# A change to a kernel

A Trainium2 kernel in Tile. Each change is traced through the code before it is run; then its result is given, and at the end why.

## The inputs

From the reference program:

~~~python
kernel_name = 'mk_cond_resid_d2_seqx_r2_08221c'
_drawn_inputs = setup_inputs
def setup_inputs(seed: int=0):
    np.random.seed(seed)
    _w = jnp.asarray
    def _rec_inputs():
        import jax
        import jax.numpy as jnp
        _rk = jax.random.key(seed)
        x = -0.0003929 + 0.9999 * jax.random.normal(jax.random.fold_in(_rk, 1), (4, 1024, 1024), jnp.float32)
        _lenS = 1024 - jax.random.randint(jax.random.fold_in(_rk, 7), (4,), 0, max(1, 1024 // 4) + 1, jnp.int32)
        _lenS2 = 1024 - jax.random.randint(jax.random.fold_in(_rk, 8), (4,), 0, max(1, 1024 // 4) + 1, jnp.int32)
        cond_2048 = 0.00782532 + 1.00527 * jax.random.normal(jax.random.fold_in(_rk, 11), (4, 1024), jnp.float32)
        return (x, cond_2048)
    x, cond_2048 = _rec_inputs()
    def _L0_cond_setup():
        import jax, jax.numpy as jnp
        import numpy as np
        HEADS = 16
        EPS = 1e-06
        def _rms_norm(x, g):
            xf = x.astype(jnp.float32)
            y = xf * jax.lax.rsqrt(jnp.mean(xf * xf, axis=-1, keepdims=True) + EPS)
            return y.astype(x.dtype) * g
        key = jax.random.key(seed)
        ks = jax.random.split(key, 6)
        b, n, dim, emb_dim = (4, 1024, 1024, 1024)
        d_head = dim // HEADS
        return {'x': jax.random.normal(ks[0], (b, n, dim), jnp.float32), 'emb': jax.random.normal(ks[1], (b, 1, emb_dim), jnp.float32), 'W_emb': jax.random.normal(ks[2], (emb_dim, 2 * dim), jnp.float32) * emb_dim ** (-0.5), 'b_emb': jnp.zeros((2 * dim,), jnp.float32), 'g_norm': jnp.ones((dim,), jnp.float32), 'W_qkv': jax.random.normal(ks[3], (dim, 3 * dim), jnp.float32) * dim ** (-0.5), 'g_q': jnp.ones((d_head,), jnp.float32), 'g_k': jnp.ones((d_head,), jnp.float32), 'W_out': jax.random.normal(ks[4], (dim, dim), jnp.float32) * dim ** (-0.5)}
    _L0_cond_all = _L0_cond_setup()
    _L0_cond_in = {k: v for k, v in _L0_cond_all.items() if k in ('W_emb', 'b_emb', 'g_norm', 'W_qkv', 'g_q', 'g_k', 'W_out')}
    del _L0_cond_all
    def _L1_cond_setup():
        import jax, jax.numpy as jnp
        import numpy as np
        key = jax.random.key(seed)
        k1, k2, k3 = jax.random.split(key, 3)
        B, L, D, K = (4, 2048, 1024, 4)
        x = jax.random.normal(k1, (B, L, D), dtype=jnp.float32)
        w = jax.random.normal(k2, (K, 1, D), dtype=jnp.float32) * 0.1
        b = jax.random.normal(k3, (D,), dtype=jnp.float32) * 0.1
        return {'x': x, 'w': w, 'b': b}
    _L1_cond_all = _L1_cond_setup()
    _L1_cond_in = {k: v for k, v in _L1_cond_all.items() if k in ('b',)}
    del _L1_cond_all
    return {'x': x, 'cond_2048': cond_2048, 'L0_cond_W_emb': _L0_cond_in['W_emb'], 'L0_cond_b_emb': _L0_cond_in['b_emb'], 'L0_cond_g_norm': _L0_cond_in['g_norm'], 'L0_cond_W_qkv': _L0_cond_in['W_qkv'], 'L0_cond_g_q': _L0_cond_in['g_q'], 'L0_cond_g_k': _L0_cond_in['g_k'], 'L0_cond_W_out': _L0_cond_in['W_out'], 'L1_cond_b': _L1_cond_in['b']}
def setup_inputs(seed=0):
    import zlib
    import numpy as np
    out = dict(_drawn_inputs(seed))
    spreads = {'L0_cond_b_emb': (0.0, 0.1),
     'L0_cond_g_norm': (1.0, 0.578),
     'L0_cond_g_q': (1.0, 0.6),
     'L0_cond_g_k': (1.0, 0.6)}
    factors = {}
    for name, (base, spread) in spreads.items():
        noise = np.random.default_rng([zlib.crc32(name.encode()), seed]).standard_normal(out[name].shape)
        drawn = base * np.exp(spread * noise) if base else spread * noise
        out[name] = jnp.asarray(drawn.astype(out[name].dtype))
    for name, factor in factors.items():
        out[name] = (out[name] * factor).astype(out[name].dtype)
    return out
~~~

## The kernel

This version passes the check below.

~~~python
import math
from contextlib import ExitStack
from itertools import accumulate
import concourse.bass as bass
import concourse.tile as tile
from concourse import bass_isa, mybir
from concourse.masks import make_identity
from concourse._compat import with_exitstack
F32 = mybir.dt.float32
AF = mybir.ActivationFunctionType
ALU = mybir.AluOpType
AX = mybir.AxisListType
P = 128
HEADS = 16
EPS = 1e-06
@with_exitstack
def kernel_body(
    ctx: ExitStack,
    tc: tile.TileContext,
    x: bass.AP,
    cond: bass.AP,
    w_emb: bass.AP,
    b_emb: bass.AP,
    g_norm: bass.AP,
    w_qkv: bass.AP,
    g_q: bass.AP,
    g_k: bass.AP,
    w_out: bass.AP,
    conv_b: bass.AP,
    out: bass.AP,
):
    nc = tc.nc
    B, N, DIM = x.shape
    D = DIM // HEADS
    NJ = DIM // P
    NT = N // P
    HN = N // 2
    HT = NT // 2
    TAPS = cond.shape[0]
    PAD = TAPS - 1
    W3 = 3 * P
    KH = NJ // 2
    assert 2 * D == P and HN == 512 and B == TAPS
    const = ctx.enter_context(tc.tile_pool(name="const", bufs=1))
    wpool = ctx.enter_context(tc.tile_pool(name="wpool", bufs=1))
    apool = ctx.enter_context(tc.tile_pool(name="apool", bufs=1))
    small = ctx.enter_context(tc.tile_pool(name="small", bufs=2))
    ps_s = ctx.enter_context(tc.tile_pool(name="ps_s", bufs=2, space=bass.MemoryType.PSUM))
    ps_m = ctx.enter_context(tc.tile_pool(name="ps_m", bufs=3, space=bass.MemoryType.PSUM))
    ps_a = ctx.enter_context(tc.tile_pool(name="ps_a", bufs=1, space=bass.MemoryType.PSUM))
    engines = {
        mybir.EngineType.PE,
        mybir.EngineType.DVE,
        mybir.EngineType.Activation,
        mybir.EngineType.Pool,
    }
    ctx.enter_context(tc.manual_schedule(engines=engines))
    pending = []
    def defer(n, key, step):
        pending.append([n, key, step])
    def tick():
        for entry in pending:
            entry[0] -= 1
        for entry in [e for e in pending if e[0] <= 0]:
            pending.remove(entry)
            entry[2]()
    def need(*key):
        for entry in [e for e in pending if e[1] == key]:
            pending.remove(entry)
            entry[2]()
    turn = [0]
    def evacuate(dst, src):
        turn[0] ^= 1
        if turn[0]:
            nc.scalar.copy(dst, src)
        else:
            nc.vector.tensor_copy(dst, src)
    ident = const.tile([P, P], F32, name="ident")
    make_identity(nc, ident)
    ones = const.tile([P, D], F32, name="ones")
    nc.vector.memset(ones, 1.0)
    R_COND, R_G, R_CB, R_BE = 0, TAPS * NJ, (TAPS + 1) * NJ, (TAPS + 2) * NJ
    R_GQ = R_BE + 2 * NJ
    NR = R_GQ + 2
    rows = apool.tile([P, HN], F32, tag="junk", name="rows", bufs=1)[:NR, :P]
    nc.sync.dma_start(rows[R_COND:R_G, :], cond.rearrange("k (j p) -> (k j) p", p=P))
    nc.sync.dma_start(rows[R_G:R_CB, :], g_norm.rearrange("(j p) -> j p", p=P))
    nc.sync.dma_start(rows[R_CB:R_BE, :], conv_b.rearrange("(j p) -> j p", p=P))
    nc.sync.dma_start(rows[R_BE:R_GQ, :], b_emb.rearrange("(j p) -> j p", p=P))
    for i, g in enumerate((g_q, g_k)):
        for h in range(2):
            nc.sync.dma_start(rows[R_GQ + i : R_GQ + i + 1, h * D : (h + 1) * D], g.rearrange("(o d) -> o d", o=1))
    cols_ps = ps_m.tile([P, 512], F32, tag="m", name="cols_ps")
    nc.tensor.transpose(cols_ps[:, :NR], rows, ident[:NR, :NR])
    cols = const.tile([P, NR], F32, name="cols")
    nc.vector.tensor_copy(cols, cols_ps[:, :NR])
    condT = apool.tile([P, HN], F32, tag="rec", name="condT", bufs=1)
    condT = condT[:, : NJ * B].rearrange("p (j b) -> p j b", b=B)
    nc.vector.tensor_copy(condT, cols[:, R_COND:R_G].rearrange("p (b j) -> p j b", j=NJ))
    gqk = const.tile([P, 1], F32, name="gqk")
    nc.vector.scalar_tensor_tensor(
        gqk,
        cols[:, R_GQ : R_GQ + 1],
        1.0 / math.sqrt(D),
        cols[:, R_GQ + 1 : R_GQ + 2],
        ALU.mult,
        ALU.mult,
    )
    tap_self = const.tile([P, NJ], F32, name="tap_self")
    nc.vector.tensor_scalar_add(tap_self, cols[:, R_COND + PAD * NJ : R_G], 1.0)
    halo = const.tile([P, NJ, PAD], F32, name="halo")
    mod_sb = []
    for g in range(2):
        mod_ps = ps_s.tile([P, 2, HN], F32, tag="s", name=f"mod_ps_{g}")
        for k in range(NJ):
            we = apool.tile([P, 2, HN], F32, tag="sp", name=f"we_{g}_{k}", bufs=9)
            nc.sync.dma_start(
                we, w_emb[k * P : (k + 1) * P, g * DIM : (g + 1) * DIM].rearrange("p (h d) -> p h d", h=2)
            )
            for h in range(2):
                nc.tensor.matmul(
                    mod_ps[:B, h, :], condT[:, k, :], we[:, h, :], start=(k == 0), stop=(k == NJ - 1)
                )
        mod_sb.append(apool.tile([P, DIM], F32, tag=("mx", "sum")[g], name=f"mod_sb_{g}", bufs=1))
        evacuate(mod_sb[g][:B, :], mod_ps[:B].rearrange("p h d -> p (h d)"))
    modT_ps = ps_m.tile([P, 512], F32, tag="m", name="modT_ps")[:, : 2 * NJ * B]
    for c in range(2 * NJ):
        nc.tensor.transpose(
            modT_ps[:, c * B : (c + 1) * B], mod_sb[c // NJ][:B, c % NJ * P : (c % NJ + 1) * P], ident[:B, :B]
        )
    mod = const.tile([P, 2 * NJ, B], F32, name="mod")
    nc.vector.tensor_add(
        mod,
        modT_ps.rearrange("p (c b) -> p c b", b=B),
        cols[:, R_BE:R_GQ].unsqueeze(2).to_broadcast([P, 2 * NJ, B]),
    )
    gain = mod[:, :NJ, :]
    nc.vector.scalar_tensor_tensor(
        gain,
        mod[:, :NJ, :],
        1.0,
        cols[:, R_G:R_CB].unsqueeze(2).to_broadcast([P, NJ, B]),
        ALU.add,
        ALU.mult,
    )
    class Quarter:
        def __init__(self, b, q):
            self.b, self.q = b, q
        def load(self):
            b, q = self.b, self.q
            self.xt = {}
            for i in range(2):
                t0 = (2 * q + i) * P
                for g in range(2):
                    xt = apool.tile([P, HN], F32, tag="xt", name=f"xt_{b}_{q}_{i}_{g}", bufs=4)
                    nc.sync.dma_start(xt, x[b, t0 : t0 + P, g * HN : (g + 1) * HN])
                    self.xt[i, g] = xt
            defer(2, ("x", b, q), self.squares)
            defer(3, ("x", b, q), self.root)
            defer(4, ("x", b, q), self.scale)
        def squares(self):
            b, q = self.b, self.q
            self.ss = small.tile([P, 2, 2], F32, tag="ss", name=f"ss_{b}_{q}")
            for i in range(2):
                for g in range(2):
                    sq = apool.tile([P, HN], F32, tag="junk", name=f"xsq_{b}_{q}_{i}_{g}", bufs=1)
                    nc.scalar.activation(sq, self.xt[i, g], AF.Square, accum_out=self.ss[:, i, g : g + 1])
        def root(self):
            self.rn = small.tile([P, 2], F32, tag="rn", name=f"rn_{self.b}_{self.q}")
            nc.vector.tensor_add(self.rn, self.ss[:, :, 0], self.ss[:, :, 1])
            nc.vector.tensor_scalar(self.rn, self.rn, 1.0 / DIM, EPS, ALU.mult, ALU.add)
            nc.scalar.activation(self.rn, self.rn, AF.Sqrt)
        def scale(self):
            nc.vector.reciprocal(self.rn, self.rn)
            for i in range(2):
                for g in range(2):
                    nc.vector.tensor_scalar_mul(self.xt[i, g], self.xt[i, g], self.rn[:, i : i + 1])
        def chunks(self, g):
            b, q = self.b, self.q
            need("x", b, q)
            if g == 0:
                self.xnT = apool.tile([P, NJ, 2 * P], F32, tag="xnT", name=f"xnT_{b}_{q}", bufs=4)
            tp = ps_m.tile([P, 2, 2 * P], F32, tag="m", name=f"xtp_{b}_{q}_{g}")
            for jj in range(2):
                j = 2 * g + jj
                for i in range(2):
                    nc.tensor.transpose(
                        tp[:, jj, i * P : (i + 1) * P],
                        self.xt[i, j // KH][:, j % KH * P : (j % KH + 1) * P],
                        ident,
                    )
            for jj in range(2):
                j = 2 * g + jj
                dst = self.xnT[:, j, :]
                s, t = gain[:, j, b : b + 1], mod[:, NJ + j, b : b + 1]
                if jj:
                    nc.scalar.activation(dst, tp[:, jj, :], AF.Identity, bias=t, scale=s)
                else:
                    nc.vector.tensor_scalar(dst, tp[:, jj, :], s, t, ALU.mult, ALU.add)
    class Pair:
        def __init__(self, b, c):
            self.b, self.c = b, c
            self.qk = {}
        def load(self):
            b, c = self.b, self.c
            self.w = []
            for kh in range(2):
                w = wpool.tile([P, KH, W3], F32, tag="w", name=f"w_{b}_{c}_{kh}", bufs=3)
                for s in range(3):
                    col = s * DIM + c * P
                    nc.sync.dma_start(
                        w[:, :, s * P : (s + 1) * P],
                        w_qkv[kh * HN : (kh + 1) * HN, col : col + P].rearrange("(k p) d -> p k d", p=P),
                    )
                self.w.append(w)
        def begin(self):
            b, c = self.b, self.c
            self.v = apool.tile([P, NT, P], F32, tag="v", name=f"v_{b}_{c}", bufs=3)
            self.qT, self.kT = {}, {}
        def project(self, t, kh):
            b, c = self.b, self.c
            if kh == 0:
                self.pm = ps_m.tile([P, 512], F32, tag="m", name=f"pqkv_{b}_{c}_{t}")
            pm = self.pm
            for k in range(kh * KH, (kh + 1) * KH):
                nc.tensor.matmul(
                    pm[:, :W3],
                    quarters[b, t // 2].xnT[:, k, t % 2 * P : (t % 2 + 1) * P],
                    self.w[k // KH][:, k % KH, :],
                    start=(k == 0),
                    stop=(k == NJ - 1),
                )
            if kh == 0:
                return
            g = t // HT
            if t % HT == 0:
                self.qk[g] = apool.tile([P, HT, 2 * P], F32, tag="qk", name=f"qk_{b}_{c}_{g}", bufs=2)
            nc.scalar.copy(self.qk[g][:, t % HT, :], pm[:, : 2 * P])
            nc.vector.tensor_copy(self.v[:, t, :], pm[:, 2 * P : W3])
            if t % HT == HT - 1:
                for n, step in ((1, self.squares), (2, self.sums), (3, self.root), (4, self.scale)):
                    defer(n, ("qk", b, c, g), lambda step=step: step(g))
        def squares(self, g):
            qk = self.qk[g].rearrange("p t (h d) -> p (t h) d", d=D)
            self.sq = []
            for i in range(2):
                sq = apool.tile([P, 2 * HT, D], F32, tag="x", name=f"sq_{self.b}_{self.c}_{g}_{i}", bufs=6)
                nc.scalar.activation(sq, qk[:, 2 * HT * i : 2 * HT * (i + 1), :], AF.Square)
                self.sq.append(sq)
        def sums(self, g):
            self.ms = small.tile([P, 4 * HT], F32, tag="ms", name=f"ms_{self.b}_{self.c}_{g}")
            for i in range(2):
                nc.vector.tensor_reduce(self.ms[:, 2 * HT * i : 2 * HT * (i + 1)], self.sq[i], AX.X, ALU.add)
            nc.vector.tensor_scalar(self.ms, self.ms, 1.0 / D, EPS, ALU.mult, ALU.add)
        def root(self, g):
            nc.scalar.activation(self.ms, self.ms, AF.Sqrt)
        def scale(self, g):
            qk = self.qk[g].rearrange("p t (h d) -> p (t h) d", d=D)
            nc.vector.reciprocal(self.ms, self.ms)
            nc.vector.tensor_mul(qk, qk, self.ms.unsqueeze(2).to_broadcast([P, 4 * HT, D]))
        def transposes(self, g, s):
            b, c = self.b, self.c
            need("qk", b, c, g)
            tp = ps_m.tile([P, HN], F32, tag="m", name=f"qkt_{b}_{c}_{g}_{s}")
            for i in range(HT):
                nc.tensor.transpose(
                    tp[:, i * P : (i + 1) * P], self.qk[g][:, i, s * P : (s + 1) * P], ident
                )
            tag = ("qT", "kT")[s]
            dst = apool.tile([P, HN], F32, tag=tag, name=f"{tag}_{b}_{c}_{g}", bufs=3)
            if s:
                nc.vector.tensor_scalar_mul(dst, tp, gqk)
            else:
                nc.scalar.copy(dst, tp)
            (self.qT, self.kT)[s][g] = dst
    class Unit:
        def __init__(self, pr, half):
            self.pr, self.half = pr, half
            self.name = f"{pr.b}_{pr.c}_{half}"
            self.sp = []
        def scores(self, kts):
            pr = self.pr
            for kt in kts:
                ps = ps_s.tile([P, 2, HN], F32, tag="s", name=f"s_{self.name}_{kt}")
                for h in range(2):
                    nc.tensor.matmul(
                        ps[:, h, :],
                        pr.kT[kt // HT][h * D : (h + 1) * D, kt % HT * P : (kt % HT + 1) * P],
                        pr.qT[self.half][h * D : (h + 1) * D, :],
                        start=True,
                        stop=True,
                    )
                sp = apool.tile([P, 2, HN], F32, tag="sp", name=f"sp_{self.name}_{kt}", bufs=9)
                nc.scalar.copy(sp, ps)
                self.sp.append(sp)
                if kt:
                    defer(1, ("mx", self.name), lambda kt=kt: self.running(kt))
        def running(self, kt):
            if kt == 1:
                self.mx = apool.tile([P, 2, HN], F32, tag="mx", name=f"mx_{self.name}", bufs=1)
            nc.vector.tensor_max(self.mx, self.mx if kt > 1 else self.sp[0], self.sp[kt])
        def maximum(self):
            need("mx", self.name)
            self.mb = apool.tile([P, 2, HN], F32, tag="mb", name=f"mb_{self.name}", bufs=1)
            nc.gpsimd.partition_all_reduce(
                self.mb.rearrange("p h q -> p (h q)"),
                self.mx.rearrange("p h q -> p (h q)"),
                P,
                bass_isa.ReduceOp.max,
            )
        def broadcast(self):
            mb = ps_s.tile([P, 2, HN], F32, tag="s", name=f"mbp_{self.name}")
            nc.scalar.copy(mb, self.mb)
            self.mb = mb
            self.sum = apool.tile([P, 2, HN], F32, tag="sum", name=f"sum_{self.name}", bufs=1)
        def softmax(self, kts):
            for kt in kts:
                sp = self.sp[kt]
                nc.vector.tensor_sub(sp, sp, self.mb)
                nc.scalar.activation(sp, sp, AF.Exp)
                if kt:
                    nc.gpsimd.tensor_tensor(self.sum, self.sum if kt > 1 else self.sp[0], sp, ALU.add)
        def values(self, kts):
            if kts[0] == 0:
                self.pav = ps_a.tile([P, HN], F32, tag="a", name=f"pav_{self.name}")
            for kt in kts:
                for h in range(2):
                    nc.tensor.matmul(
                        self.pav[h * D : (h + 1) * D, :],
                        self.pr.v[:, kt, h * D : (h + 1) * D],
                        self.sp[kt][:, h, :],
                        start=(kt == 0),
                        stop=(kt == NT - 1),
                    )
        def finish(self):
            b, c = self.pr.b, self.pr.c
            tot = ps_m.tile([P, HN], F32, tag="m", name=f"tot_{self.name}")
            for h in range(2):
                nc.tensor.matmul(
                    tot[h * D : (h + 1) * D, :], ones, self.sum[:, h, :], start=True, stop=True
                )
            rec = apool.tile([P, HN], F32, tag="rec", name=f"rec_{self.name}", bufs=1)
            nc.vector.reciprocal(rec, tot)
            oT = apool.tile([P, HN], F32, tag="oT", name=f"oT_{self.name}", bufs=22)
            nc.vector.tensor_mul(oT, self.pav, rec)
            oTs[b, c, self.half] = oT
    class Out:
        def __init__(self, b, j, half):
            self.b, self.j, self.half = b, j, half
            self.name = f"{b}_{j}_{half}"
        def load(self):
            b, j, half = self.b, self.j, self.half
            js = slice(j * P, (j + 1) * P)
            self.xc = apool.tile([P, HT, P], F32, tag="x", name=f"xc_{self.name}", bufs=6)
            nc.sync.dma_start(
                self.xc, x[b, half * HN : (half + 1) * HN, js].rearrange("(t p) d -> p t d", p=P)
            )
            self.w = []
            for kh in range(2):
                w = wpool.tile([P, KH, P], F32, tag="wo", name=f"wo_{self.name}_{kh}", bufs=3)
                nc.sync.dma_start(w, w_out[kh * HN : (kh + 1) * HN, js].rearrange("(k p) d -> p k d", p=P))
                self.w.append(w)
            defer(4, ("wo", self.name), self.diagonal)
        def diagonal(self):
            d = self.w[self.j // KH][:, self.j % KH, :]
            nc.vector.tensor_add(d, d, ident)
        def residual(self):
            xp = ps_m.tile([P, 512], F32, tag="m", name=f"xp_{self.name}")
            for i in range(HT):
                nc.tensor.transpose(xp[:, i * P : (i + 1) * P], self.xc[:, i, :], ident)
            self.x1 = apool.tile([P, PAD + HN], F32, tag="x1", name=f"x1_{self.name}", bufs=1)
            nc.scalar.copy(self.x1[:, PAD:], xp)
        def product(self, kh):
            b, j, half, x1 = self.b, self.j, self.half, self.x1
            need("wo", self.name)
            if kh == 0:
                self.pm = ps_m.tile([P, 512], F32, tag="m", name=f"po_{self.name}")
            for k in range(kh * KH, (kh + 1) * KH):
                nc.tensor.matmul(
                    self.pm,
                    self.w[kh][:, k % KH, :],
                    oTs[b, k, half],
                    start=(k == 0),
                    stop=(k == NJ - 1),
                )
            if kh == 0:
                return
            if half:
                nc.vector.tensor_copy(x1[:, :PAD], halo[:, j, :])
            else:
                nc.vector.memset(x1[:, :PAD], 0.0)
            nc.vector.tensor_add(x1[:, PAD:], x1[:, PAD:], self.pm)
            defer(1, ("y", self.name), self.last_tap)
            defer(2, ("y", self.name), self.taps)
        def last_tap(self):
            self.y = apool.tile([P, HN], F32, tag="x", name=f"y_{self.name}", bufs=6)
            nc.scalar.activation(
                self.y,
                self.x1[:, PAD:],
                AF.Identity,
                bias=cols[:, R_CB + self.j : R_CB + self.j + 1],
                scale=tap_self[:, self.j : self.j + 1],
            )
        def taps(self):
            for k in range(PAD - 1, -1, -1):
                r = R_COND + k * NJ + self.j
                nc.vector.scalar_tensor_tensor(
                    self.y, self.x1[:, k : k + HN], cols[:, r : r + 1], self.y, ALU.mult, ALU.add
                )
            if self.half == 0:
                nc.vector.tensor_copy(halo[:, self.j, :], self.x1[:, HN : HN + PAD])
        def store(self):
            b, j, half = self.b, self.j, self.half
            need("y", self.name)
            tp = ps_m.tile([P, 512], F32, tag="m", name=f"otp_{self.name}")
            for i in range(HT):
                nc.tensor.transpose(
                    tp[:, i * P : (i + 1) * P], self.y[:, i * P : (i + 1) * P], ident
                )
            ot = apool.tile([P, HT, P], F32, tag="x", name=f"ot_{self.name}", bufs=6)
            evacuate(ot.rearrange("p t d -> p (t d)"), tp)
            nc.gpsimd.dma_start(
                out[b, half * HN : (half + 1) * HN, j * P : (j + 1) * P].rearrange("(t p) d -> p t d", p=P), ot
            )
    SHARES = (0.06, 0.15, 0.06, 0.30, 0.43)
    LEAD = 3
    quarters, pairs, oTs, outs = {}, {}, {}, {}
    NB = 2 * NJ
    NTILES = B * NJ * NT
    def ahead(T):
        n, t = divmod(T, NT)
        b, c = divmod(n, NJ)
        pieces = []
        if t == 0:
            pairs[b, c] = Pair(b, c)
            pieces.append((0.0, pairs[b, c].load))
        if c == 0 and t % 2 == 0:
            quarters[b, t // 2] = Quarter(b, t // 2)
            pieces.append((0.0, quarters[b, t // 2].load))
        return pieces
    def tile(T):
        n, t = divmod(T, NT)
        b, c = divmod(n, NJ)
        pieces = []
        ends, te = divmod(T - LEAD, NT)
        if ends < 0 or te % HT != HT - 1:
            turns = {}
        else:
            pr = pairs[divmod(ends, NJ)]
            turns = {s: (0.45, lambda s=s: pr.transposes(te // HT, s)) for s in range(2)}
        if turns:
            pieces.append(turns[1])
        if T < NTILES:
            pr_ = pairs[b, c]
            if t == 0:
                pieces.append((0.0, pr_.begin))
            if c == 0 and t % 2 == 0:
                for g in range(4):
                    pieces.append((0.45, lambda g=g: quarters[b, t // 2].chunks(g)))
            pieces.append((2.6, lambda: pr_.project(t, 0)))
            if turns:
                pieces.append(turns[0])
            pieces.append((2.6, lambda: pr_.project(t, 1)))
        elif turns:
            pieces.append(turns[0])
        return pieces
    def out_load(m):
        if m < B * NB and m not in outs:
            b, i = divmod(m, NB)
            outs[m] = Out(b, i % NJ, i // NJ)
            outs[m].load()
    def out_pieces(m):
        return [
            (0.0, lambda: out_load(m)),
            (0.45, lambda: outs[m].residual()),
            (0.0, lambda: out_load(m + 1)),
            (3.5, lambda: outs[m].product(0)),
            (3.5, lambda: outs[m].product(1)),
        ]
    AHEAD = 2
    plan = [2, 1, 1, 1, 1, 1, 1, 1, 1, 1, 1, 1, 1, 1, 1, 0]
    last_plan = [2, 1, 1, 1, 1, 1, 1, 1, 1, 1, 0, 1, 0, 1, 2, 1]
    assert sum(plan) == NB and sum(last_plan) == NB and len(plan) == NB
    late = []
    def store():
        while late:
            late.pop(0)()
    def between(p):
        b, i = divmod(p, NB)
        slots = []
        for T in range(4 * p + NT + LEAD, 4 * p + NT + LEAD + 4):
            slots.append(tile(T) if T < NTILES + LEAD else [])
            if T + AHEAD < NTILES:
                slots[-1] += ahead(T + AHEAD)
        pl = last_plan if b == B - 1 else plan
        ks = range(sum(pl[:i]), sum(pl[: i + 1])) if b else ()
        slots[0].append((0.45, store))
        for a, k in enumerate(ks):
            m = (b - 1) * NB + k
            slots[a] += out_pieces(m)
            if a:
                slots[a].append((0.45, store))
            slots[a].append((0.0, lambda m=m: late.append(outs[m].store)))
        return [piece for slot in slots for piece in slot]
    def cut(pieces, shares):
        ends = list(accumulate(shares))
        total = sum(t for t, _ in pieces)
        stretches, done = [[] for _ in shares], 0.0
        for t, piece in pieces:
            at = (done + t / 2) / max(total, 1e-9) * ends[-1]
            stretches[next((i for i, e in enumerate(ends) if at < e), len(ends) - 1)].append((t, piece))
            done += t
        return stretches
    def run(pieces):
        for t, piece in pieces:
            piece()
            if t:
                tick()
    run(ahead(0))
    for T in range(NT + LEAD):
        run(tile(T))
        run(ahead(T + AHEAD))
    LAST = (B - 1) * NB
    own = []
    for m in range(LAST, LAST + NJ - 1):
        own += out_pieces(m) + [(0.45, store), (0.0, lambda m=m: late.append(outs[m].store))]
    last = None
    for p in range(B * NB):
        unit = Unit(pairs[divmod(p // 2, NJ)], p % 2)
        stretches = cut(between(p), SHARES)
        if p == B * NB - 1:
            stretches = cut(between(p), SHARES[:2]) + cut(own, SHARES[2:])
        stretches = iter(stretches)
        def fill():
            run(next(stretches))
        unit.scores((0, 1))
        tick()
        if last is not None:
            last.values(range(0, HT))
            tick()
        fill()
        unit.scores((2, 3))
        tick()
        fill()
        unit.scores((4, 5))
        tick()
        if last is not None:
            last.values(range(HT, NT))
            tick()
            last.finish()
            tick()
        fill()
        unit.scores((6, 7))
        unit.maximum()
        tick()
        fill()
        unit.broadcast()
        steps = [(0, 1), (2, 3), (4, 5), (6, 7)]
        unit.softmax(steps.pop(0))
        for t, piece in next(stretches):
            run([(t, piece)])
            if t >= 1.0 and steps:
                unit.softmax(steps.pop(0))
        for kts in steps:
            unit.softmax(kts)
        last = unit
    last.values(range(NT))
    tick()
    last.finish()
    tick()
    for m in range(LAST + NJ - 1, B * NB):
        run(out_pieces(m) + [(0.45, store)])
        late.append(outs[m].store)
    store()
_INS = [
    "x",
    "cond_2048",
    "L0_cond_W_emb",
    "L0_cond_b_emb",
    "L0_cond_g_norm",
    "L0_cond_W_qkv",
    "L0_cond_g_q",
    "L0_cond_g_k",
    "L0_cond_W_out",
    "L1_cond_b",
]
_OUTS = [((4, 1024, 1024), "float32")]
def kernel(**inputs):
    import numpy as _np
    import concourse.bacc as _bacc
    import concourse.tile as _tile
    from concourse import mybir as _mybir
    from concourse.bass_utils import run_bass_kernel_spmd as _run
    nc = _bacc.Bacc("TRN2", target_bir_lowering=False, num_devices=1)
    arrays, args = {}, []
    for name in _INS:
        a = _np.ascontiguousarray(inputs[name])
        arrays[f"in_{name}_dram"] = a
        args.append(nc.dram_tensor(f"in_{name}_dram", a.shape, _mybir.dt.from_np(a.dtype), kind="ExternalInput").ap())
    for i, (shape, dtype) in enumerate(_OUTS):
        dt = _mybir.dt.from_np(_np.dtype(dtype))
        args.append(nc.dram_tensor(f"out_{i}_dram", shape, dt, kind="ExternalOutput").ap())
    with _tile.TileContext(nc) as tc:
        kernel_body(tc, *args)
    r = _run(nc, [arrays], core_ids=[0])
    return r.results[0]["out_0_dram"]
~~~

## The check

Each version is built for the chip and then run in the instruction-level simulator with its race detector on. The run must end, and the outputs must be finite and agree with the reference within bounds. A version can fail by a data race, a semaphore race, a deadlock, NaN or inf, wrong values, a read of memory that it has not written, or a refusal by the build. The simulator fills memory that was never written with NaN and refuses most reads of bytes that still belong to an earlier tile. Tile gives a tile its slot at its first write; tiles of one tag take their slots in the order in which the code first writes them, while other ready work may be reordered; a deadlock over slots is found when the kernel is built.

## Change 1, to the kernel above

~~~diff
--- before.py
+++ after.py
@@ -1,6 +1,6 @@
 import math
 from contextlib import ExitStack
-from itertools import accumulate
+from itertools import accumulate, count
 import concourse.bass as bass
 import concourse.tile as tile
 from concourse import bass_isa, mybir
@@ -55,19 +55,24 @@
         mybir.EngineType.Pool,
     }
     ctx.enter_context(tc.manual_schedule(engines=engines))
+    clock = [0.0]
     pending = []
-    def defer(n, key, step):
-        pending.append([n, key, step])
-    def tick():
-        for entry in pending:
-            entry[0] -= 1
-        for entry in [e for e in pending if e[0] <= 0]:
+    serial = count()
+    def defer(delay, key, step):
+        pending.append((clock[0] + delay, next(serial), key, step))
+    def flush(due):
+        while True:
+            ready = [e for e in pending if due(e)]
+            if not ready:
+                return
+            entry = min(ready, key=lambda e: e[:2])
             pending.remove(entry)
-            entry[2]()
+            entry[3]()
+    def tick(us):
+        clock[0] += us
+        flush(lambda e: e[0] <= clock[0])
     def need(*key):
-        for entry in [e for e in pending if e[1] == key]:
-            pending.remove(entry)
-            entry[2]()
+        flush(lambda e: e[2] == key)
     turn = [0]
     def evacuate(dst, src):
         turn[0] ^= 1
@@ -79,10 +84,12 @@
     make_identity(nc, ident)
     ones = const.tile([P, D], F32, name="ones")
     nc.vector.memset(ones, 1.0)
+    eps = const.tile([P, 1], F32, name="eps")
+    nc.vector.memset(eps, EPS)
     R_COND, R_G, R_CB, R_BE = 0, TAPS * NJ, (TAPS + 1) * NJ, (TAPS + 2) * NJ
     R_GQ = R_BE + 2 * NJ
     NR = R_GQ + 2
-    rows = apool.tile([P, HN], F32, tag="junk", name="rows", bufs=1)[:NR, :P]
+    rows = apool.tile([P, HN], F32, tag="xs", name="rows", bufs=2)[:NR, :P]
     nc.sync.dma_start(rows[R_COND:R_G, :], cond.rearrange("k (j p) -> (k j) p", p=P))
     nc.sync.dma_start(rows[R_G:R_CB, :], g_norm.rearrange("(j p) -> j p", p=P))
     nc.sync.dma_start(rows[R_CB:R_BE, :], conv_b.rearrange("(j p) -> j p", p=P))
@@ -109,10 +116,84 @@
     tap_self = const.tile([P, NJ], F32, name="tap_self")
     nc.vector.tensor_scalar_add(tap_self, cols[:, R_COND + PAD * NJ : R_G], 1.0)
     halo = const.tile([P, NJ, PAD], F32, name="halo")
+    xnTs, oTs, rn, chunks = {}, {}, {}, {}
+    class Norm:
+        def __init__(self, b, tiles, parts=2):
+            self.b, self.tiles = b, tiles
+            n = len(tiles)
+            self.name = f"{b}_{tiles[0]}"
+            self.ss = small.tile([P, NT * 2], F32, tag="ss", name=f"ss_{self.name}", bufs=3)
+            self.ss = self.ss[:, : n * parts].rearrange("p (g i) -> p i g" if parts > 2 else "p (i g) -> p i g", i=n)
+            self.rn = small.tile([P, NT], F32, tag="rn", name=f"rn_{self.name}", bufs=3)[:, :n]
+            for i, t in enumerate(tiles):
+                rn[b, t] = self, self.rn[:, i : i + 1]
+        def squares(self, i):
+            t0 = self.tiles[i] * P
+            for g in range(2):
+                xs = apool.tile([P, HN], F32, tag="xs", name=f"xs_{self.name}_{i}_{g}", bufs=2)
+                nc.sync.dma_start(xs, x[self.b, t0 : t0 + P, g * HN : (g + 1) * HN])
+                defer(5.0 + g, ("x", self.name), lambda xs=xs, g=g: self.square(xs, i, g))
+        def square(self, xs, i, g):
+            nc.scalar.activation(xs, xs, AF.Square, accum_out=self.ss[:, i, g : g + 1])
+        def squares_of(self, chunk):
+            for i in range(2):
+                xs = apool.tile([P, HN], F32, tag="xs", name=f"xs_{chunk.name}_{i}", bufs=2)
+                at = self.ss[:, i, chunk.g : chunk.g + 1]
+                nc.scalar.activation(xs[:, : 2 * P], chunk.x[:, i, :], AF.Square, accum_out=at)
+        def root(self):
+            need("x", self.name)
+            nc.vector.tensor_reduce(self.rn, self.ss, AX.X, ALU.add)
+            nc.scalar.activation(self.rn, self.rn, AF.Sqrt, bias=eps, scale=1.0 / DIM)
+            nc.vector.reciprocal(self.rn, self.rn)
+    class Chunk:
+        def __init__(self, s):
+            self.b, q = divmod(s // 4, 4)
+            self.q, self.g = q, s % 4
+            self.name = f"{self.b}_{q}_{self.g}"
+        def load(self):
+            q, g = self.q, self.g
+            self.x = apool.tile([P, 2, 2 * P], F32, tag="xg", name=f"xg_{self.name}", bufs=4)
+            nc.sync.dma_start(
+                self.x,
+                x[self.b, 2 * q * P : 2 * (q + 1) * P, 2 * g * P : 2 * (g + 1) * P].rearrange(
+                    "(i p) d -> p i d", p=P
+                ),
+            )
+            if self.name[:3] != "0_0":
+                defer(6.5, ("xg", self.name), self.scale)
+        def scale(self):
+            for i in range(2):
+                xi = self.x[:, i, :]
+                nc.scalar.activation(xi, xi, AF.Identity, scale=rn[self.b, 2 * self.q + i][1])
+        def transposes(self):
+            b, q, g = self.b, self.q, self.g
+            need("xg", self.name)
+            if g == 0:
+                xnTs[b, q] = apool.tile([P, NJ, 2 * P], F32, tag="xnT", name=f"xnT_{b}_{q}", bufs=4)
+            tp = ps_m.tile([P, 2, 2 * P], F32, tag="m", name=f"xtp_{self.name}")
+            for jj in range(2):
+                for i in range(2):
+                    nc.tensor.transpose(
+                        tp[:, jj, i * P : (i + 1) * P], self.x[:, i, jj * P : (jj + 1) * P], ident
+                    )
+            for jj in range(2):
+                j = 2 * g + jj
+                dst = xnTs[b, q][:, j, :]
+                s, t = gain[:, j, b : b + 1], mod[:, NJ + j, b : b + 1]
+                nc.scalar.activation(dst, tp[:, jj, :], AF.Identity, bias=t, scale=s)
     mod_sb = []
     for g in range(2):
         mod_ps = ps_s.tile([P, 2, HN], F32, tag="s", name=f"mod_ps_{g}")
         for k in range(NJ):
+            if (g, k) == (1, 0):
+                first = Norm(0, (0, 1), parts=4)
+                for s in range(4):
+                    chunks[s] = Chunk(s)
+                    chunks[s].load()
+                    first.squares_of(chunks[s])
+                first.root()
+                for s in range(4):
+                    chunks[s].scale()
             we = apool.tile([P, 2, HN], F32, tag="sp", name=f"we_{g}_{k}", bufs=9)
             nc.sync.dma_start(
                 we, w_emb[k * P : (k + 1) * P, g * DIM : (g + 1) * DIM].rearrange("p (h d) -> p h d", h=2)
@@ -143,60 +224,6 @@
         ALU.add,
         ALU.mult,
     )
-    class Quarter:
-        def __init__(self, b, q):
-            self.b, self.q = b, q
-        def load(self):
-            b, q = self.b, self.q
-            self.xt = {}
-            for i in range(2):
-                t0 = (2 * q + i) * P
-                for g in range(2):
-                    xt = apool.tile([P, HN], F32, tag="xt", name=f"xt_{b}_{q}_{i}_{g}", bufs=4)
-                    nc.sync.dma_start(xt, x[b, t0 : t0 + P, g * HN : (g + 1) * HN])
-                    self.xt[i, g] = xt
-            defer(2, ("x", b, q), self.squares)
-            defer(3, ("x", b, q), self.root)
-            defer(4, ("x", b, q), self.scale)
-        def squares(self):
-            b, q = self.b, self.q
-            self.ss = small.tile([P, 2, 2], F32, tag="ss", name=f"ss_{b}_{q}")
-            for i in range(2):
-                for g in range(2):
-                    sq = apool.tile([P, HN], F32, tag="junk", name=f"xsq_{b}_{q}_{i}_{g}", bufs=1)
-                    nc.scalar.activation(sq, self.xt[i, g], AF.Square, accum_out=self.ss[:, i, g : g + 1])
-        def root(self):
-            self.rn = small.tile([P, 2], F32, tag="rn", name=f"rn_{self.b}_{self.q}")
-            nc.vector.tensor_add(self.rn, self.ss[:, :, 0], self.ss[:, :, 1])
-            nc.vector.tensor_scalar(self.rn, self.rn, 1.0 / DIM, EPS, ALU.mult, ALU.add)
-            nc.scalar.activation(self.rn, self.rn, AF.Sqrt)
-        def scale(self):
-            nc.vector.reciprocal(self.rn, self.rn)
-            for i in range(2):
-                for g in range(2):
-                    nc.vector.tensor_scalar_mul(self.xt[i, g], self.xt[i, g], self.rn[:, i : i + 1])
-        def chunks(self, g):
-            b, q = self.b, self.q
-            need("x", b, q)
-            if g == 0:
-                self.xnT = apool.tile([P, NJ, 2 * P], F32, tag="xnT", name=f"xnT_{b}_{q}", bufs=4)
-            tp = ps_m.tile([P, 2, 2 * P], F32, tag="m", name=f"xtp_{b}_{q}_{g}")
-            for jj in range(2):
-                j = 2 * g + jj
-                for i in range(2):
-                    nc.tensor.transpose(
-                        tp[:, jj, i * P : (i + 1) * P],
-                        self.xt[i, j // KH][:, j % KH * P : (j % KH + 1) * P],
-                        ident,
-                    )
-            for jj in range(2):
-                j = 2 * g + jj
-                dst = self.xnT[:, j, :]
-                s, t = gain[:, j, b : b + 1], mod[:, NJ + j, b : b + 1]
-                if jj:
-                    nc.scalar.activation(dst, tp[:, jj, :], AF.Identity, bias=t, scale=s)
-                else:
-                    nc.vector.tensor_scalar(dst, tp[:, jj, :], s, t, ALU.mult, ALU.add)
     class Pair:
         def __init__(self, b, c):
             self.b, self.c = b, c
@@ -225,7 +252,7 @@
             for k in range(kh * KH, (kh + 1) * KH):
                 nc.tensor.matmul(
                     pm[:, :W3],
-                    quarters[b, t // 2].xnT[:, k, t % 2 * P : (t % 2 + 1) * P],
+                    xnTs[b, t // 2][:, k, t % 2 * P : (t % 2 + 1) * P],
                     self.w[k // KH][:, k % KH, :],
                     start=(k == 0),
                     stop=(k == NJ - 1),
@@ -236,10 +263,11 @@
             if t % HT == 0:
                 self.qk[g] = apool.tile([P, HT, 2 * P], F32, tag="qk", name=f"qk_{b}_{c}_{g}", bufs=2)
             nc.scalar.copy(self.qk[g][:, t % HT, :], pm[:, : 2 * P])
-            nc.vector.tensor_copy(self.v[:, t, :], pm[:, 2 * P : W3])
+            nc.scalar.copy(self.v[:, t, :], pm[:, 2 * P : W3])
             if t % HT == HT - 1:
-                for n, step in ((1, self.squares), (2, self.sums), (3, self.root), (4, self.scale)):
-                    defer(n, ("qk", b, c, g), lambda step=step: step(g))
+                steps = ((0.6, self.squares), (2.2, self.sums), (4.2, self.root), (6.2, self.scale))
+                for delay, step in steps:
+                    defer(delay, ("qk", b, c, g), lambda step=step: step(g))
         def squares(self, g):
             qk = self.qk[g].rearrange("p t (h d) -> p (t h) d", d=D)
             self.sq = []
@@ -251,9 +279,8 @@
             self.ms = small.tile([P, 4 * HT], F32, tag="ms", name=f"ms_{self.b}_{self.c}_{g}")
             for i in range(2):
                 nc.vector.tensor_reduce(self.ms[:, 2 * HT * i : 2 * HT * (i + 1)], self.sq[i], AX.X, ALU.add)
-            nc.vector.tensor_scalar(self.ms, self.ms, 1.0 / D, EPS, ALU.mult, ALU.add)
         def root(self, g):
-            nc.scalar.activation(self.ms, self.ms, AF.Sqrt)
+            nc.scalar.activation(self.ms, self.ms, AF.Sqrt, bias=eps, scale=1.0 / D)
         def scale(self, g):
             qk = self.qk[g].rearrange("p t (h d) -> p (t h) d", d=D)
             nc.vector.reciprocal(self.ms, self.ms)
@@ -269,7 +296,7 @@
             tag = ("qT", "kT")[s]
             dst = apool.tile([P, HN], F32, tag=tag, name=f"{tag}_{b}_{c}_{g}", bufs=3)
             if s:
-                nc.vector.tensor_scalar_mul(dst, tp, gqk)
+                nc.scalar.activation(dst, tp, AF.Identity, scale=gqk)
             else:
                 nc.scalar.copy(dst, tp)
             (self.qT, self.kT)[s][g] = dst
@@ -294,14 +321,14 @@
                 nc.scalar.copy(sp, ps)
                 self.sp.append(sp)
                 if kt:
-                    defer(1, ("mx", self.name), lambda kt=kt: self.running(kt))
+                    defer(1.2, ("mx", self.name), lambda kt=kt: self.running(kt))
+                tick(PAIR)
         def running(self, kt):
             if kt == 1:
                 self.mx = apool.tile([P, 2, HN], F32, tag="mx", name=f"mx_{self.name}", bufs=1)
             nc.vector.tensor_max(self.mx, self.mx if kt > 1 else self.sp[0], self.sp[kt])
         def maximum(self):
-            need("mx", self.name)
-            self.mb = apool.tile([P, 2, HN], F32, tag="mb", name=f"mb_{self.name}", bufs=1)
+            self.mb = apool.tile([P, 2, HN], F32, tag="sum", name=f"mb_{self.name}", bufs=1)
             nc.gpsimd.partition_all_reduce(
                 self.mb.rearrange("p h q -> p (h q)"),
                 self.mx.rearrange("p h q -> p (h q)"),
@@ -313,13 +340,21 @@
             nc.scalar.copy(mb, self.mb)
             self.mb = mb
             self.sum = apool.tile([P, 2, HN], F32, tag="sum", name=f"sum_{self.name}", bufs=1)
-        def softmax(self, kts):
-            for kt in kts:
-                sp = self.sp[kt]
-                nc.vector.tensor_sub(sp, sp, self.mb)
-                nc.scalar.activation(sp, sp, AF.Exp)
-                if kt:
-                    nc.gpsimd.tensor_tensor(self.sum, self.sum if kt > 1 else self.sp[0], sp, ALU.add)
+        def shift(self, kt):
+            nc.vector.tensor_sub(self.sp[kt], self.sp[kt], self.mb)
+        def weigh(self, kt):
+            sp = self.sp[kt]
+            nc.scalar.activation(sp, sp, AF.Exp)
+            if kt:
+                nc.gpsimd.tensor_tensor(self.sum, self.sum if kt > 1 else self.sp[0], sp, ALU.add)
+        def softmax(self):
+            key = ("exp", self.name)
+            defer(TO_MAX, key, self.maximum)
+            defer(TO_SPREAD, key, self.broadcast)
+            for kt in range(NT):
+                at = TO_SHIFT + kt * STEP
+                defer(at, key, lambda kt=kt: self.shift(kt))
+                defer(at + TO_EXP, key, lambda kt=kt: self.weigh(kt))
         def values(self, kts):
             if kts[0] == 0:
                 self.pav = ps_a.tile([P, HN], F32, tag="a", name=f"pav_{self.name}")
@@ -332,6 +367,7 @@
                         start=(kt == 0),
                         stop=(kt == NT - 1),
                     )
+                tick(PAIR)
         def finish(self):
             b, c = self.pr.b, self.pr.c
             tot = ps_m.tile([P, HN], F32, tag="m", name=f"tot_{self.name}")
@@ -339,6 +375,10 @@
                 nc.tensor.matmul(
                     tot[h * D : (h + 1) * D, :], ones, self.sum[:, h, :], start=True, stop=True
                 )
+            tick(2 * PAIR)
+            defer(0.1, ("oT", b, c, self.half), lambda: self.divide(tot))
+        def divide(self, tot):
+            b, c = self.pr.b, self.pr.c
             rec = apool.tile([P, HN], F32, tag="rec", name=f"rec_{self.name}", bufs=1)
             nc.vector.reciprocal(rec, tot)
             oT = apool.tile([P, HN], F32, tag="oT", name=f"oT_{self.name}", bufs=22)
@@ -360,10 +400,10 @@
                 w = wpool.tile([P, KH, P], F32, tag="wo", name=f"wo_{self.name}_{kh}", bufs=3)
                 nc.sync.dma_start(w, w_out[kh * HN : (kh + 1) * HN, js].rearrange("(k p) d -> p k d", p=P))
                 self.w.append(w)
-            defer(4, ("wo", self.name), self.diagonal)
+            defer(4.5 if j < KH else 8.0, ("wo", self.name), self.diagonal)
         def diagonal(self):
             d = self.w[self.j // KH][:, self.j % KH, :]
-            nc.vector.tensor_add(d, d, ident)
+            (nc.vector if self.b == B - 1 else nc.gpsimd).tensor_tensor(d, d, ident, ALU.add)
         def residual(self):
             xp = ps_m.tile([P, 512], F32, tag="m", name=f"xp_{self.name}")
             for i in range(HT):
@@ -373,6 +413,8 @@
         def product(self, kh):
             b, j, half, x1 = self.b, self.j, self.half, self.x1
             need("wo", self.name)
+            for k in range(NJ):
+                need("oT", b, k, half)
             if kh == 0:
                 self.pm = ps_m.tile([P, 512], F32, tag="m", name=f"po_{self.name}")
             for k in range(kh * KH, (kh + 1) * KH):
@@ -390,8 +432,8 @@
             else:
                 nc.vector.memset(x1[:, :PAD], 0.0)
             nc.vector.tensor_add(x1[:, PAD:], x1[:, PAD:], self.pm)
-            defer(1, ("y", self.name), self.last_tap)
-            defer(2, ("y", self.name), self.taps)
+            defer(1.2, ("y", self.name), self.last_tap)
+            defer(2.4, ("y", self.name), self.taps)
         def last_tap(self):
             self.y = apool.tile([P, HN], F32, tag="x", name=f"y_{self.name}", bufs=6)
             nc.scalar.activation(
@@ -419,12 +461,15 @@
                 )
             ot = apool.tile([P, HT, P], F32, tag="x", name=f"ot_{self.name}", bufs=6)
             evacuate(ot.rearrange("p t d -> p (t d)"), tp)
-            nc.gpsimd.dma_start(
+            nc.sync.dma_start(
                 out[b, half * HN : (half + 1) * HN, j * P : (j + 1) * P].rearrange("(t p) d -> p t d", p=P), ot
             )
-    SHARES = (0.06, 0.15, 0.06, 0.30, 0.43)
+    PAIR = 0.9
+    TO_MAX, TO_SPREAD, TO_SHIFT, TO_EXP, STEP = 2.6, 6.5, 7.6, 1.3, 1.55
+    BEHIND = 20.0
+    SHARES = (0.25, 0.5, 0.25)
     LEAD = 3
-    quarters, pairs, oTs, outs = {}, {}, {}, {}
+    pairs, outs, norms = {}, {}, {}
     NB = 2 * NJ
     NTILES = B * NJ * NT
     def ahead(T):
@@ -434,10 +479,23 @@
         if t == 0:
             pairs[b, c] = Pair(b, c)
             pieces.append((0.0, pairs[b, c].load))
-        if c == 0 and t % 2 == 0:
-            quarters[b, t // 2] = Quarter(b, t // 2)
-            pieces.append((0.0, quarters[b, t // 2].load))
+        if c == NJ - 1 and b + 1 < B and t in (3, 4):
+            for g in range(2):
+                pieces.append((0.0, lambda g=g: chunk_load(16 * (b + 1) + (t - 3) * 2 + g)))
+        if c == NJ - 2 and b + 1 < B:
+            if t == 0:
+                norms[b + 1, 0] = Norm(b + 1, range(NT))
+            pieces.append((0.0, lambda: norms[b + 1, 0].squares(t)))
+        if c == NJ - 1 and b + 1 < B and t == 1:
+            pieces.append((0.0, norms[b + 1, 0].root))
         return pieces
+    def chunk_load(s):
+        if s < 16 * B:
+            chunks[s] = Chunk(s)
+            chunks[s].load()
+    def chunk(s):
+        early = [] if s % 16 >= 12 and s // 16 < B else [(0.0, lambda: chunk_load(s + 4))]
+        return [(0.45, lambda: chunks[s].transposes())] + early
     def tile(T):
         n, t = divmod(T, NT)
         b, c = divmod(n, NJ)
@@ -454,13 +512,16 @@
             pr_ = pairs[b, c]
             if t == 0:
                 pieces.append((0.0, pr_.begin))
-            if c == 0 and t % 2 == 0:
-                for g in range(4):
-                    pieces.append((0.45, lambda g=g: quarters[b, t // 2].chunks(g)))
-            pieces.append((2.6, lambda: pr_.project(t, 0)))
-            if turns:
-                pieces.append(turns[0])
-            pieces.append((2.6, lambda: pr_.project(t, 1)))
+            s = 4 * (4 * (b + 1 if c else b) + (t // 2 + 1 if c == 0 else 0)) + t % 2 * 2
+            norm = c == 0 and t < NT - 2 or c == NJ - 1 and t >= NT - 2 and b + 1 < B
+            for kh in range(2):
+                if norm and n:
+                    pieces += chunk(s + kh)
+                elif norm and t % 2:
+                    pieces += chunk(s - 2 + 2 * kh) + chunk(s - 1 + 2 * kh)
+                pieces.append((2.6, lambda kh=kh: pr_.project(t, kh)))
+                if turns and kh == 0:
+                    pieces.append(turns[0])
         elif turns:
             pieces.append(turns[0])
         return pieces
@@ -479,7 +540,7 @@
         ]
     AHEAD = 2
     plan = [2, 1, 1, 1, 1, 1, 1, 1, 1, 1, 1, 1, 1, 1, 1, 0]
-    last_plan = [2, 1, 1, 1, 1, 1, 1, 1, 1, 1, 0, 1, 0, 1, 2, 1]
+    last_plan = [2, 1, 1, 1, 1, 1, 1, 0, 1, 0, 1, 0, 1, 2, 3, 0]
     assert sum(plan) == NB and sum(last_plan) == NB and len(plan) == NB
     late = []
     def store():
@@ -514,11 +575,28 @@
     def run(pieces):
         for t, piece in pieces:
             piece()
-            if t:
-                tick()
+            tick(t)
+    def split(pieces):
+        left, n = BEHIND, len(pieces)
+        while n and left > 0:
+            n -= 1
+            left -= pieces[n][0]
+        return cut(pieces[:n], SHARES) + [pieces[n:]]
     run(ahead(0))
+    for q in range(1, NT // 2):
+        norms[q] = Norm(0, (2 * q, 2 * q + 1))
+    for i in range(2):
+        norms[1].squares(i)
+    for s in range(4):
+        run(chunk(s))
+    norms[1].root()
     for T in range(NT + LEAD):
+        q = T // 2 + 2
+        if q < NT // 2:
+            norms[q].squares(T % 2)
         run(tile(T))
+        if q < NT // 2 and T % 2:
+            norms[q].root()
         run(ahead(T + AHEAD))
     LAST = (B - 1) * NB
     own = []
@@ -527,47 +605,32 @@
     last = None
     for p in range(B * NB):
         unit = Unit(pairs[divmod(p // 2, NJ)], p % 2)
-        stretches = cut(between(p), SHARES)
+        stretches = split(between(p))
         if p == B * NB - 1:
-            stretches = cut(between(p), SHARES[:2]) + cut(own, SHARES[2:])
+            stretches = cut(between(p), SHARES) + [own]
         stretches = iter(stretches)
         def fill():
             run(next(stretches))
         unit.scores((0, 1))
-        tick()
         if last is not None:
+            need("exp", last.name)
             last.values(range(0, HT))
-            tick()
         fill()
         unit.scores((2, 3))
-        tick()
         fill()
         unit.scores((4, 5))
-        tick()
         if last is not None:
             last.values(range(HT, NT))
-            tick()
             last.finish()
-            tick()
         fill()
         unit.scores((6, 7))
-        unit.maximum()
-        tick()
+        need("mx", unit.name)
+        unit.softmax()
         fill()
-        unit.broadcast()
-        steps = [(0, 1), (2, 3), (4, 5), (6, 7)]
-        unit.softmax(steps.pop(0))
-        for t, piece in next(stretches):
-            run([(t, piece)])
-            if t >= 1.0 and steps:
-                unit.softmax(steps.pop(0))
-        for kts in steps:
-            unit.softmax(kts)
         last = unit
+    need("exp", last.name)
     last.values(range(NT))
-    tick()
     last.finish()
-    tick()
     for m in range(LAST + NJ - 1, B * NB):
         run(out_pieces(m) + [(0.45, store)])
         late.append(outs[m].store)
~~~

### Trace

**1. The hunks in order.**
- Imports gain `count`.
- `defer`, `tick` and `need` move from counts to a `clock` in microseconds; `flush` emits by (time, serial).
- New `eps` constant; `rows` moves from tag `junk` to `xs` (bufs=2).
- `Norm` (tags `ss`, `rn`, bufs=3) and `Chunk` (tag `xg`, bufs=4) replace `Quarter`; the first four chunks run inside the embedding loop.
- `project` reads `xnTs`; some DVE work moves to ACT; both `Sqrt` calls take `bias=eps`.
- `mb` shares tag `sum` (bufs=1); softmax becomes deferred `shift` and `weigh` steps; `divide` is deferred.
- `diagonal` goes to GpSimd for b<3; the store goes to `nc.sync`.
- `ahead`, `tile`, `last_plan`, `split`, the prologue and the unit loop are rewritten.

**2. Operands.** `bias=eps` is [128,1] in SBUF, memset before use. `scale=gqk` and `scale=rn[...]` are [128,1] pointers; the Trainium skill lets ACTIVATE take scale and bias as per-partition pointers. `gqk` is written before any pair. GpSimd's `diagonal` touches only `d` and `ident`, both SBUF, so the rule that GpSimd cannot reach PSUM is kept. SBUF falls: `xt` 8 KiB, `junk` 2 KiB and `mb` 4 KiB go; `xg` 8 KiB and `xs` 4 KiB come. Nothing here is refused.

**3. The first norm.** `Norm(0, (0, 1), parts=4)` views `ss[:, :8]` as `p i g`. `squares_of` writes all eight columns for chunks 0..3, then `first.root()`, then the four `scale()` calls. `Chunk.load` skips its deferral when `self.name[:3]` is "0_0". Write precedes read here.

**4. `xs` with two slots.** `norms[1].squares(0)` and `squares(1)` issue four DMAs, with squares due at 5.0, 6.0, 5.0, 6.0. Emission by (time, serial) is i0g0, i1g0, i0g1, i1g1. Could ACT block on a DMA without a slot? i0g0 frees a slot, i1g0's DMA takes it, i1g0 and i0g1 follow, and i1g1 gets a freed slot. No cycle arises.

**5. Does softmax finish before the next unit's copies need `sp`?** With `bufs=9`, the next unit's `sp_1` needs the previous unit's `sp[0]`, whose readers include `weigh(1)`. The last `weigh` is due at 7.6 + 7·1.55 + 1.3 = 19.75. `split` puts at least 20.0 of pieces after `softmax()` when they exist. An ordinary `between` has 4·5.2 + 0.9 + 0.45 = 22.15. At p=61, T=255 gives 5.2, two outs 14.9, two stores 0.9 and the T=258 transposes 0.9, so 21.9. At p=62, three outs and three stores give 23.7. Every `weigh` is emitted before the next `scores((0, 1))`.

**6. Tag `sum`.** `maximum` writes `mb` at +2.6, after `last.finish()` has emitted the reads of the older `sum`. `weigh(1)` first writes the new `sum` after `broadcast` has read `mb` into PSUM. The order is consistent.

**7. Who writes `rn` before `Chunk.scale` reads it?** `scale` uses `scale=rn[self.b, 2 * self.q + i][1]`, which is only the AP. It calls no `root` and no `need("x", ...)`. So clock arithmetic alone decides whether `nc.vector.tensor_reduce(self.rn, ...)` comes first.

Prologue: the clock starts at 0. `norms[1].squares` runs, then `chunk(0..3)` tick 0.45 each, to 1.8, loading chunks 4..7. Their `scale` is due no earlier than 0.45 + 6.5 = 6.95. `norms[1].root()` follows at 1.8. Batch 0's second quarter is safe.

T=0: `norms[2].squares(0)`. In `tile(0)`, `n` is 0 and `t % 2` is 0, so no chunk pieces run, only `begin` at 0.0 and two `project` pieces, and the clock goes 1.8 → 7.0.

T=1: q=2, `norms[2].squares(1)`. In `tile(1)`, s = 4·(0 + 1) + 2 = 6. There are no `turns`, since T − LEAD is negative. The pieces are `chunk(4)`, `chunk(5)`, `project(1, 0)`, `chunk(6)`, `chunk(7)`, `project(1, 1)`:
- `transposes(4)` and tick: 7.45. Then `chunk_load(8)` defers `scale` to 7.45 + 6.5 = 13.95.
- `transposes(5)`: 7.90, and chunk 9 is due at 14.40.
- `project(1, 0)`: 10.50.
- `transposes(6)`: 10.95; `transposes(7)`: 11.40.
- `project(1, 1)`, then `tick(2.6)`: 14.00.

**8. The last tick of T=1.** `tick` flushes all entries with due time ≤ 14.00. The squares of `norms[2]` from T=1 are due at 12.0 and 13.0. Chunk 8's `scale` at 13.95 is also due and is emitted here, inside `run(tile(1))`. Chunk 8 is b=0, q=2, g=0, so it reads `rn[0, 4]` and `rn[0, 5]`, columns of `norms[2].rn`. The only writers of that tile are in `norms[2].root()`, called afterwards by `if q < NT // 2 and T % 2: norms[q].root()`.

Could something have emitted that root earlier? `norms[q].root()` in the loop is the sole call for q=2, and T=0 fails `T % 2`. Could rounding hold the entry back? The margin is 0.05 µs against double precision. Could `scale` be skipped? The name is "0_2_0", so the guard lets it defer. Nothing closes the suspicion: the ACT instruction reading `rn_0_4` precedes the tile's first write in program order.

**9. What the read finds.** The `rn` tag has three slots; `first` and `norms[1]` have taken two. `rn_0_4` is third and has had no write, so its bytes are either without a slot or unwritten. Dependency tracking goes by the order of accesses, so the later `root` becomes a write after this read and cannot rescue it. If the read were let through, NaN fill would multiply chunk 8.

**10. The remaining places.** T=3 repeats the pattern for `norms[3]` and chunk 12 (`chunk(8)` loads it): due 6.95 after the tile's start against a tile of 7.0. For b ≥ 1, `norms[b + 1, 0].root` is a piece at c=7, t=1, before the chunk loads at t=3 and 4, so those are ordered. `diagonal` at 8.0 for j ≥ KH reads a weight slot freed by the preceding out's `product(0)`, the next piece after the load; at most 7.2 of ticks can separate them. `last_plan` sums to 16, with the eighth out done at i=6 and the last at i=14, which fits 22 `oT` slots.

**11. Weighing.** The softmax, `sum`, `xs` and `oT` changes look ordered. The premature `scale(8)` is fixed by Python-time arithmetic and so is independent of schedule. It should be met first, as a read of a `rn` tile nobody has written; NaN in values would be only its consequence, and a build objection is a lesser possibility.

Verdict before the run: it reads memory that it has not written, or goes out of bounds (chance of passing: 4 in 100).

### Result

The version read memory that it had not written, or went out of bounds.

~~~text
RuntimeError: Attempt to read data for sbuf tensor rn_0_4_245 (id: 53) accessed memory that's uninitialized
~~~

## Trying a fix

Steps 7 and 8 found this: `rn_0_4` in the message is the tile of `norms[2]`, read by chunk 8's `scale` at 13.95, before its `root()`. `scale` must ensure its norm's root first; step 10's chunk 12 needs the same, so the cure belongs in `Chunk.scale`.

~~~diff
--- before.py
+++ after.py
@@ -121,4 +121,5 @@
         def __init__(self, b, tiles, parts=2):
             self.b, self.tiles = b, tiles
+            self.rooted = False
             n = len(tiles)
             self.name = f"{b}_{tiles[0]}"
@@ -142,4 +143,7 @@
                 nc.scalar.activation(xs[:, : 2 * P], chunk.x[:, i, :], AF.Square, accum_out=at)
         def root(self):
+            if self.rooted:
+                return
+            self.rooted = True
             need("x", self.name)
             nc.vector.tensor_reduce(self.rn, self.ss, AX.X, ALU.add)
@@ -164,4 +168,5 @@
         def scale(self):
             for i in range(2):
+                rn[self.b, 2 * self.q + i][0].root()
                 xi = self.x[:, i, :]
                 nc.scalar.activation(xi, xi, AF.Identity, scale=rn[self.b, 2 * self.q + i][1])
~~~

Each `scale` now calls its norm's `root` first, and the flag makes every call after the first empty. For chunks 8 and 12 both `squares` calls precede the tile that reaches the scale, so all four columns of `ss` are written. `flush` looks for ready entries anew after each step, so the nested `need` is safe. No tile is added. The remaining risk is a slot deadlock or another ordering fault in the large change that the first message hid. Chance of passing: 82 in 100.

The patched version passed the check.

The run confirms the cure in the simulator, and the patched version was not run on a chip. Chunks 8 and 12 get their root by demand. This gives up distance: sums, `Sqrt` and reciprocal now stand directly before the scale. `root` still trusts that both `squares` calls were made, since `need` flushes only what was deferred and `rooted` would block a later repair.

## Why change 1 failed

The rule is that a read needs its operand's write earlier in program order; a later write cannot supply it. It comes from the code, and the failing run bears it out.

Before the change, `Quarter` deferred `squares`, `root` and `scale` under one key, and `chunks` called `need("x", b, q)`, so the three came out in that order, whether their counts of 2, 3 and 4 ran out or `need` called them.

On a chip (not run) the harm is real: the later `root` cannot supply an earlier read, so chunk 8 would be scaled by whatever bytes the slot held.

The trace in hindsight. Steps 7 and 8 decided it; recounted, their clock values hold.

Step 10 holds in "at most 7.2 of ticks can separate them": the piece after `out_load(m + 1)` is `product(0)` of out m, and the most that a cut puts between the two is `scores((4, 5))`, `values(range(HT, NT))` and `finish`, 1.8 + 3.6 + 1.8, under the 8.0 of the deferral. Its arithmetic for T=3 holds as well.

Step 9 gave NaN only for a read that was let through; the read itself was refused, as step 11 expected. The result settles the rounding doubt of step 8, and the pass of the patched version is consistent with steps 4 to 6.

To carry over. When a deferral by count becomes a deferral by clock, add up the ticks between each deferred read and the call that emits its operand's only write, and see whether the read demands that write or merely expects it to have happened.
